# A change to a kernel

A Trainium2 kernel in Tile for eight cores. Each change is traced through the code before it is run; then its result is given, and at the end why.

## The inputs

From the reference program:

~~~python
kernel_name = 'mk_adaln_attn_ffn_d1_seqx_r8_ec3b6a'
~~~

The reference program's inputs, by name, type and shape, before any split over the cores:

~~~text
x: bfloat16 [8, 128, 256]
cond_2048: bfloat16 [8, 256]
L0_cond_coupling: bfloat16 [256, 256]
L0_cond_bias: bfloat16 [256]
L0_attn_qkv: bfloat16 [256, 768]
L0_attn_o_proj: bfloat16 [256, 256]
L0_attn_gamma: bfloat16 [256]
L0_attn_beta: bfloat16 [256]
L0_cond2_Wq: bfloat16 [16, 128, 8]
L0_cond2_Wk: bfloat16 [16, 128, 8]
L0_cond2_Wv: bfloat16 [16, 128, 8]
L0_cond2_Wo: bfloat16 [128, 128]
L0_ffn_w_gate_up: bfloat16 [2048, 256]
L0_ffn_w_down: bfloat16 [256, 1024]
~~~

## The kernel

This version passes the check below.

~~~python
import numpy as np
import ml_dtypes
import concourse.bass as bass
import concourse.tile as tile
from concourse import mybir
F32 = mybir.dt.float32
BF16 = mybir.dt.bfloat16
ALU = mybir.AluOpType
ACT = mybir.ActivationFunctionType
AX = mybir.AxisListType
T = 128
N = 256
H = 0.01
EPS = 0.08
AL = 0.7
BE = 0.8
KP = H * EPS
DQMAX = 0.02
QMAX = 17.0
CC = H**3 / 3.0
def _tables():
    x = KP * BE
    R = 1 - x + x**2 / 2 - x**3 / 6 + x**4 / 24
    w0 = (1 - R) / x
    ps = AL / BE
    t = np.arange(T)
    Rt = R**t
    S = np.zeros((T, T))
    for tp in range(1, T):
        S[0, tp] = w0 * R ** (tp - 1) / 2
        for j in range(1, tp):
            S[j, tp] = w0 * (R ** (tp - 1 - j) + R ** (tp - j)) / 2
        S[tp, tp] = w0 / 2
    I = np.eye(T)
    L1 = -KP * H * S
    L2 = (1 - x / 2) * L1 - (KP * H / 2) * I
    L4 = (1 - x) * L1 - KP * H * I
    L = np.stack([L1, L2, L4 + L1, -L1], axis=1)
    def hl(v):
        hi = v.astype(ml_dtypes.bfloat16).astype(np.float64)
        return hi, v - hi
    rows = np.zeros((6, 5, T))
    rows[0] = 1.0
    rows[1] = -1.0
    for v, f in ((0, None), (1, 0.0), (2, 0.0), (3, 0.5), (4, 1.0)):
        if f is None:
            rows[1, v] = -0.5
            continue
        uq = 1 - (1 - f * x) * Rt
        uo = -ps * uq
        if v == 1:
            uq = uq - KP * 0.6 * t
        rows[2, v], rows[3, v] = hl(uq)
        rows[4, v], rows[5, v] = hl(uo)
    rows = rows[[4, 5, 0, 1, 2, 3]]
    return rows.astype(ml_dtypes.bfloat16), L.astype(ml_dtypes.bfloat16)
def input_shard_spec():
    core = ("core_a", "core_b", "hbm")
    return {"x": (core, None, None), "cond_2048": (core, None)}
def kernel(tc, ins, outs):
    nc = tc.nc
    out = outs[0]
    V, S, G, PE = nc.vector, nc.scalar, nc.gpsimd, nc.tensor
    const_cm = tc.sbuf_pool(name="const", bufs=1)
    const = const_cm.__enter__()
    psum_cm = tc.psum_pool(name="psum", bufs=1)
    psum = psum_cm.__enter__()
    cnt = [0]
    def bank(shape, dt=F32, tag="sv", bufs=None):
        bufs = {"sv": 4, "pr": 3, "dm": 1}[tag]
        cnt[0] += 1
        w = 512 if dt == F32 else 1024
        t = psum.tile([128, w], dt, name=f"{tag}{cnt[0]}", tag=tag, bufs=bufs)
        n = int(np.prod(shape[1:]))
        v = t[0 : shape[0], 0:n]
        if len(shape) == 3:
            v = v.rearrange("p (a b) -> p a b", a=shape[1])
        return v
    def sb(shape, dt, name):
        return const.tile(shape, dt, name=name)
    rows_np, L_np = _tables()
    rows_d = nc.inline_tensor(rows_np, name="rows_tab")
    L_d = nc.inline_tensor(L_np, name="drift_tab")
    order = tc.manual_schedule()
    order.__enter__()
    rows = sb([128, N], BF16, "rows")
    xs = sb([128, N], BF16, "xs")
    Cn = sb([128, 2, N], BF16, "Cn")
    rtab = sb([128, 5, T], BF16, "rtab")
    L = sb([128, 4, T], BF16, "L")
    gb = sb([2, N], BF16, "gb")
    WT = sb([128, 6, N], BF16, "WT")
    Wop = sb([128, 2, N], BF16, "Wop")
    w2 = sb([128, 3, 8], BF16, "w2")
    Wo2 = sb([128, 128], BF16, "Wo2")
    hB = sb([128, N], BF16, "hB")
    WguT = sb([128, 2, 2048], BF16, "WguT")
    WdT = sb([128, 8, N], BF16, "WdT")
    cond = ins["cond_2048"]
    ident = sb([128, 128], BF16, "ident")
    V.memset(rows[:], 1.0)
    G.memset(rtab[:], 0.0)
    wide = sb([128, 512], BF16, "wide")
    V.memset(wide[:], 1.0)
    ones = wide[:, 0:128]
    nc.sync.dma_start(out=xs[:], in_=ins["x"][0])
    nc.scalar.dma_start(out=Cn[:], in_=ins["L0_cond_coupling"][:, :].rearrange("(a p) m -> p a m", p=128))
    nc.sync.dma_start(out=rows[3:6, :], in_=cond[0:1, :].broadcast_to([3, N]))
    nc.scalar.dma_start(out=rows[2:3, :], in_=ins["L0_cond_bias"][:].rearrange("(o n) -> o n", o=1))
    nc.sync.dma_start(out=rtab[0:6], in_=rows_d[:, :, :])
    nc.scalar.dma_start(out=L[:], in_=L_d[:, :, :])
    nc.sync.dma_start(out=gb[0:1, :], in_=ins["L0_attn_gamma"][:].rearrange("(o n) -> o n", o=1))
    nc.sync.dma_start(out=gb[1:2, :], in_=ins["L0_attn_beta"][:].rearrange("(o n) -> o n", o=1))
    nc.sync.dma_start(out=w2[:, 2, :], in_=ins["L0_cond2_Wv"][1])
    nc.sync.dma_start(out=Wo2[:], in_=ins["L0_cond2_Wo"][:, :])
    nc.sync.dma_start(out=Wop[:], in_=ins["L0_attn_o_proj"][:, :].rearrange("(a p) m -> p a m", p=128))
    nc.sync.dma_start(out=hB[:], in_=cond[0:1, :].broadcast_to([128, N]))
    nc.sync.dma_start(out=w2[:, 0, :], in_=ins["L0_cond2_Wq"][1])
    nc.sync.dma_start(out=w2[:, 1, :], in_=ins["L0_cond2_Wk"][1])
    nc.sync.dma_start_transpose(out=WT[:], in_=ins["L0_attn_qkv"][:, :])
    nc.sync.dma_start_transpose(out=WguT[:], in_=ins["L0_ffn_w_gate_up"][:, :])
    nc.sync.dma_start_transpose(out=WdT[:], in_=ins["L0_ffn_w_down"][:, :])
    G.memset(ident[:], 0.0)
    G.affine_select(out=ident[:], in_=ident[:], compare_op=ALU.not_equal, fill=1.0,
                    base=0, pattern=[[-1, 128]], channel_multiplier=1)
    gtab = sb([128, T], BF16, "gtab")
    G.memset(gtab[:], 0.0)
    for row, v in ((2, 1.0), (3, -0.5)):
        G.affine_select(out=gtab[:], in_=gtab[:], compare_op=ALU.not_equal, fill=v,
                        base=-row, pattern=[[0, T]], channel_multiplier=1)
    identn = sb([128, 128], BF16, "identn")
    cmask = sb([128, 128], BF16, "cmask")
    G.memset(identn[:], 0.0)
    G.affine_select(out=identn[:], in_=identn[:], compare_op=ALU.not_equal, fill=-1.0,
                    base=0, pattern=[[-1, 128]], channel_multiplier=1)
    Pc = sb([128, 2, N], BF16, "Pc")
    onesN = sb([128, 128], BF16, "onesN")
    V.memset(onesN[:], 1.0 / N)
    V.memset(Pc[:], -1.0 / N)
    hbias = sb([128, 1], F32, "hbias")
    V.memset(hbias[:], H)
    epsb = sb([128, 1], F32, "epsb")
    V.memset(epsb[:], 1e-5)
    for a in range(2):
        G.tensor_tensor(out=Pc[:, a, a * 128 : a * 128 + 128], in0=Pc[:, a, a * 128 : a * 128 + 128], in1=ident[:], op=ALU.add)
    G.memset(cmask[:], 0.0)
    G.affine_select(out=cmask[:], in_=cmask[:], compare_op=ALU.is_ge, fill=-1e30,
                    base=0, pattern=[[-1, 128]], channel_multiplier=1)
    pdm = bank([128, 512], tag="dm")
    def warm(n, w=128):
        for _ in range(n):
            PE.matmul(pdm[:, 0:w], ones, wide[:, 0:w], start=True, stop=True)
    warm(4, 512)
    warm(7)
    vT = sb([128, 2, 2], F32, "vT")
    pv = bank([128, 2, 8], tag="pr")
    for a in range(2):
        PE.matmul(pv[:, a, :], rows[:, a * 128 : a * 128 + 128], ident[:, 0:8], start=True, stop=True)
    warm(4)
    ps0 = []
    def x_mm(ps, a):
        PE.matmul(ps, xs[:, a * 128 : a * 128 + 128], ident[:], start=True, stop=False)
    def row_mm(ps, a, v):
        PE.matmul(ps, rows[:, a * 128 : a * 128 + 128], rtab[:, v, :], start=False, stop=False)
    for a in range(2):
        ps = bank([128, T])
        x_mm(ps, a)
        PE.matmul(ps, rows[:, a * 128 : a * 128 + 128], gtab[:], start=False, stop=True)
        ps0.append(ps)
    CT = sb([128, 2, N], BF16, "CT")
    pc = bank([128, 4, 128], BF16, tag="pr")
    for b in range(2):
        for a in range(2):
            PE.transpose(pc[:, b * 2 + a, :], Cn[:, a, b * 128 : b * 128 + 128], ident[:])
    Qs = [sb([128, 2, T + 1], F32, f"Qit{i}") for i in range(4)]
    z = sb([128, 2 * T + 2], F32, "z")
    s0 = sb([128, 2], F32, "s0")
    ag = sb([128, 2], F32, "ag")
    pq0 = pv[:, :, 3:4]
    S.activation(s0[:].rearrange("p (a o) -> p a o", o=1), pq0, ACT.Square)
    S.activation(ag[:], s0[:], ACT.Exp, scale=-H * 0.25)
    V.tensor_scalar(out=Qs[0][:, :, 0:1], in0=pq0, scalar1=1.0 / H, scalar2=None, op0=ALU.mult)
    V.tensor_copy(vT[:], pv[:, :, 2:4])
    q0 = vT[:, :, 1:2]
    for b in range(2):
        S.copy(CT[:, b, :].rearrange("p (a n) -> p a n", a=2), pc[:, 2 * b : 2 * b + 2, :])
    for a in range(2):
        V.tensor_tensor_scan(out=Qs[0][:, a, 1:], data0=ag[:, a : a + 1].broadcast_to([128, T]), data1=ps0[a],
                             initial=Qs[0][:, a, 0:1], op0=ALU.mult, op1=ALU.add)
    for Qt in Qs[1:]:
        G.tensor_scalar(out=Qt[:, :, 0:1], in0=q0, scalar1=1.0 / H, scalar2=None, op0=ALU.mult)
    vg = sb([128, 2, 2], F32, "vg")
    M = sb([128, 2, N], BF16, "M")
    VOw = sb([128, 2, N], BF16, "VOw")
    bB = sb([128, 2, 128], BF16, "bB")
    u = sb([128, 2, 128], BF16, "u")
    WvR = sb([128, 16, 8], BF16, "WvR")
    WvT = sb([128, 128], BF16, "WvT")
    Wvs = sb([128, 128], BF16, "Wvs")
    hf = sb([128, N], F32, "hf")
    Bm = sb([128, N], F32, "Bm")
    def p_gb():
        pg_ = bank([128, 2, 2], tag="pr")
        for a in range(2):
            PE.matmul(pg_[:, a, :], gb[0:2, a * 128 : a * 128 + 128], ident[0:2, 0:2], start=True, stop=True)
        V.tensor_copy(vg[:], pg_)
        G.tensor_copy(bB[:], vg[:, :, 1:2].broadcast_to([128, 2, 128]))
        G.tensor_copy(WvR[:], w2[:, 2:3, :].broadcast_to([128, 16, 8]))
    def p_m():
        pm = bank([128, 2, N], tag="pr")
        for a in range(2):
            for k in range(2):
                PE.matmul(pm[:, a, :], WT[:, k, a * 128 : a * 128 + 128], WT[:, 2 + k, :], start=(k == 0), stop=(k == 1))
        return lambda: S.mul(M[:], pm, 1.0 / 16.0)
    def p_vo():
        pm = bank([128, 2, N], tag="pr")
        for a in range(2):
            for k in range(2):
                PE.matmul(pm[:, a, :], WT[:, 4 + k, a * 128 : a * 128 + 128], Wop[:, k, :], start=(k == 0), stop=(k == 1))
        return lambda: S.copy(VOw[:], pm)
    def p_u():
        pu = bank([128, 2, 128], tag="pr")
        for m in range(2):
            for a in range(2):
                PE.matmul(pu[:, m, :], M[:, a, m * 128 : m * 128 + 128], bB[:, a, :], start=(a == 0), stop=(a == 1))
        return lambda: S.copy(u[:], pu)
    def p_wv():
        pt = bank([128, 128], BF16, tag="pr")
        PE.transpose(pt, WvR[:].rearrange("p g d -> p (g d)"), ident[:])
        return lambda: S.copy(WvT[:], pt)
    def p_wvs():
        pt = bank([128, 128], tag="pr")
        PE.matmul(pt, WvT[:], Wo2[:], start=True, stop=True)
        return lambda: S.copy(Wvs[:], pt)
    def p_bm():
        G.tensor_scalar(out=hf[:], in0=hB[:], scalar1=-1.0, scalar2=1.0, op0=ALU.mult, op1=ALU.add)
        G.tensor_scalar(out=Bm[:], in0=hf[:], scalar1=-1e30, scalar2=None, op0=ALU.mult)
    qT = {}
    def cast_T(Q, i):
        qb = sb([128, 2, T], BF16, f"qb{i}")
        G.tensor_copy(qb[:], Q[:, :, 0:T])
        return qb
    def pe_T(qb, i):
        pq = bank([128, 2, T], BF16, tag="pr")
        for a in range(2):
            PE.transpose(pq[:, a, :], qb[:, a, :], ident[:])
        qt = sb([128, 2, T], BF16, f"qT{i}")
        qT[i] = qt
        return lambda: S.copy(qt[:], pq)
    def drift_mm(ps, drift):
        for a in range(2):
            for i, l in drift:
                PE.matmul(ps[a], qT[i][:, a, :], L[:, l, :], start=False, stop=False)
    def pre(v):
        ps = [bank([128, T]) for _ in range(2)]
        for a in range(2):
            x_mm(ps[a], a)
            row_mm(ps[a], a, v)
        return ps
    def close_mm(ps, th, w, idm, between=lambda: None):
        for a in range(2):
            PE.matmul(ps[a], CT[:, 0, a * 128 : a * 128 + 128], th[:, 0, :], start=False, stop=False)
        between()
        PE.matmul(ps[0], idm[:], w[:, 0, :], start=False, stop=False)
        for a in range(2):
            PE.matmul(ps[a], CT[:, 1, a * 128 : a * 128 + 128], th[:, 1, :], start=False, stop=(a == 0))
        PE.matmul(ps[1], idm[:], w[:, 1, :], start=False, stop=True)
    ps = pre(1)
    pending = []
    for k in range(3):
        Q, Qn = Qs[k], Qs[k + 1]
        last = k == 2
        Qa = [Q[:, a, 0:T] for a in range(2)]
        sp = sb([128, 2, T], F32, f"spc{k}")
        th = sb([128, 2, T], BF16, f"thc{k}")
        w = sb([128, 2, T], BF16, f"wc{k}")
        A = sb([128, 2, T], F32, f"A{k}")
        if k:
            qb = cast_T(Q, k)
        S.activation(sp[:, 0, :], Qa[0], ACT.Square, scale=CC**0.5)
        S.activation(th[:, 0, :], Qa[0], ACT.Tanh, scale=H)
        S.activation(th[:, 1, :], Qa[1], ACT.Tanh, scale=H)
        V.scalar_tensor_tensor(out=w[:, 0, :], in0=sp[:, 0, :], scalar=2.0, in1=Qa[0], op0=ALU.mult, op1=ALU.mult)
        V.scalar_tensor_tensor(out=sp[:, 1, :], in0=Qa[1], scalar=CC, in1=Qa[1], op0=ALU.mult, op1=ALU.mult)
        S.activation(A[:, 0, :], sp[:, 0, :], ACT.Exp, scale=-3.0, bias=hbias[:])
        S.activation(A[:, 1, :], sp[:, 1, :], ACT.Exp, scale=-3.0, bias=hbias[:])
        V.scalar_tensor_tensor(out=w[:, 1, :], in0=sp[:, 1, :], scalar=2.0, in1=Qa[1], op0=ALU.mult, op1=ALU.mult)
        if last:
            E = sb([128, 2, T], F32, "E")
            for a in range(2):
                G.tensor_scalar(out=E[:, a, :], in0=sp[:, a, :], scalar1=-1.5, scalar2=1.0 + H / 2, op0=ALU.mult, op1=ALU.add)
            drift_mm(ps, [(1, 0)])
        close_mm(ps, th, w, ident)
        if k:
            e = pe_T(qb, k)
        nps = pre(1 if k == 0 else 2)
        if k:
            e()
        for e in pending:
            e()
        pending = []
        if k == 0:
            p_gb()
        if k == 1:
            pending.append(p_wv())
        d1 = ps
        if last:
            b = sb([128, 2, T], F32, "b")
            d1 = [b[:, a, :] for a in range(2)]
            for a in range(2):
                V.tensor_mul(d1[a], ps[a], E[:, a, :])
        for a in range(2):
            V.tensor_tensor_scan(out=Qn[:, a, 1:], data0=A[:, a, :], data1=d1[a], initial=Qn[:, a, 0:1],
                                 op0=ALU.mult, op1=ALU.add)
        ps = nps
        warm(10 if k == 0 else 6)
    Q = Qs[3]
    Qc = [Q[:, a, 0:T] for a in range(2)]
    Q1 = [Q[:, a, 1:] for a in range(2)]
    XA = sb([128, 2, T], F32, "XA")
    XB = sb([128, 2, T], F32, "XB")
    XC = sb([128, 2, T], F32, "XC")
    XD = sb([128, 2, T], F32, "XD")
    hQ = sb([128, 2, T], F32, "hQ")
    Ar = sb([128, 2, T], F32, "Ar")
    qb = cast_T(Q, 3)
    G.tensor_scalar(out=hQ[:], in0=Q[:, :, 1:], scalar1=H, scalar2=None, op0=ALU.mult)
    Qa = Qc
    for k in range(4):
        sp = sb([128, 2, T], F32, f"sr{k}")
        th = sb([128, 2, T], BF16, f"tr{k}")
        w = sb([128, 2, T], BF16, f"wr{k}")
        S.activation(th[:, 0, :], Qa[0], ACT.Tanh, scale=H)
        S.activation(sp[:, 1, :], Qa[1], ACT.Square, scale=CC**0.5)
        S.activation(th[:, 1, :], Qa[1], ACT.Tanh, scale=H)
        V.scalar_tensor_tensor(out=sp[:, 0, :], in0=Qa[0], scalar=CC, in1=Qa[0], op0=ALU.mult, op1=ALU.mult)
        for a in range(2):
            V.scalar_tensor_tensor(out=w[:, a, :], in0=sp[:, a, :], scalar=-H, in1=Qa[a], op0=ALU.add, op1=ALU.mult)
        if k == 0:
            drift_mm(ps, [(2, 0)])
        elif k == 1:
            drift_mm(ps, [(3, 1)])
        if k == 0:
            close_mm(ps, th, w, identn, lambda: pending.append(pe_T(qb, 3)))
            sr0 = sp
            nps = pre(3)
            for e in pending:
                e()
            V.scalar_tensor_tensor(out=XA[:], in0=Q[:, :, 1:], scalar=3.0, in1=Q[:, :, 0:T], op0=ALU.mult, op1=ALU.add)
            pending = [p_m()]
        else:
            close_mm(ps, th, w, identn)
        if k == 1:
            nps = pre(3)
            for e in pending:
                e()
            drift_mm(nps, [(3, 1)])
            for a in range(2):
                G.tensor_tensor(out=XB[:, a, :], in0=Q2[:, a, :], in1=XA[:, a, :], op=ALU.subtract)
            pending = [p_vo()]
        elif k == 2:
            nps = pre(4)
            for e in pending:
                e()
            drift_mm(nps, [(3, 2), (2, 3)])
            pending = [p_u()]
            V.scalar_tensor_tensor(out=XC[:, 0, :], in0=Q3[:, 0, :], scalar=2.0, in1=XB[:, 0, :], op0=ALU.mult, op1=ALU.add)
            for src in (XB, XC):
                G.tensor_tensor(out=XC[:, 1, :], in0=Q3[:, 1, :], in1=src[:, 1, :], op=ALU.add)
        if k < 3:
            Qx = sb([128, 2, T], F32, f"Q{k + 2}")
            for a in range(2):
                V.scalar_tensor_tensor(out=Qx[:, a, :], in0=ps[a], scalar=0.5 if k < 2 else 1.0, in1=Qc[a], op0=ALU.mult, op1=ALU.add)
            if k == 0:
                Q2 = Qx
            elif k == 1:
                Q3 = Qx
            else:
                Q4 = Qx
            Qa = [Qx[:, a, :] for a in range(2)]
            ps = nps
    for a in range(2):
        S.activation(Ar[:, a, :], sr0[:, a, :], ACT.Exp, scale=-3.0, bias=hbias[:])
    S.preload_act_table_set("natural_log_exp_and_others")
    for a in range(2):
        G.tensor_tensor(out=XD[:, a, :], in0=Q4[:, a, :], in1=XC[:, a, :], op=ALU.add)
    cb = sb([128, 2, T], BF16, "cb")
    dl = sb([128, 2, T], F32, "dl")
    r = sb([128, 2, T], F32, "r")
    for a in range(2):
        V.scalar_tensor_tensor(out=r[:, a, :], in0=ps[a], scalar=0.5, in1=XD[:, a, :], op0=ALU.mult, op1=ALU.add)
    for a in range(2):
        V.tensor_tensor_scan(out=dl[:, a, :], data0=Ar[:, a, :], data1=r[:, a, :], initial=0.0, op0=ALU.mult, op1=ALU.add)
    for a in range(2):
        V.scalar_tensor_tensor(out=cb[:, a, :], in0=dl[:, a, :], scalar=H / 3.0, in1=hQ[:, a, :], op0=ALU.mult, op1=ALU.add)
    p_bm()
    cnt_ = sb([128, 1], F32, "cnt")
    okb = sb([128, 1], BF16, "okb")
    bad = sb([1, 1], mybir.dt.int32, "bad")
    zz = sb([128, 2, 2 * T], F32, "zz")
    zj = sb([128, 2 * T + 2], BF16, "zj")
    S.activation(zz[:, 0, :], dl[:].rearrange("p a t -> p (a t)"), ACT.Square, scale=H / (3.0 * DQMAX))
    S.activation(z[:, 2 * T :].rearrange("p (a o) -> p a o", o=1), q0, ACT.Square, scale=1.0 / QMAX)
    zc = sb([128, 2 * T], F32, "zc")
    G.tensor_scalar(out=zc[:], in0=cb[:].rearrange("p a t -> p (a t)"), scalar1=1.0 / QMAX, scalar2=None, op0=ALU.mult)
    G.tensor_tensor(out=zz[:, 1, :], in0=zc[:], in1=zc[:], op=ALU.mult)
    G.tensor_tensor(out=z[:, 0 : 2 * T], in0=zz[:, 0, :], in1=zz[:, 1, :], op=ALU.add)
    def check_1():
        V.tensor_scalar(out=zj[:], in0=z[:], scalar1=1.0, scalar2=0.0, op0=ALU.is_le, op1=ALU.add, accum_out=cnt_[:])
    def check_2():
        V.tensor_scalar(out=okb[:], in0=cnt_[:], scalar1=float(2 * T + 2), scalar2=None, op0=ALU.not_equal)
    def check_3():
        pbad = bank([1, 1], tag="pr")
        PE.matmul(pbad, okb[:], ones[:, 0:1], start=True, stop=True)
        V.tensor_copy(bad[:], pbad)
    y = sb([128, N], BF16, "y")
    def post(cb, sfx):
        first = sfx == ""
        def sb_(shape, dt, name):
            return sb(shape, dt, name + sfx)
        x1 = sb_([128, N], F32, "x1")
        x1b = sb_([128, N], BF16, "x1b")
        c2 = sb_([128, 2, T], BF16, "c2")
        cg = sb_([128, 2, T], BF16, "cg")
        pcc = [bank([128, T]) for _ in range(2)]
        for a in range(2):
            for m in range(2):
                PE.matmul(pcc[m], Pc[:, a, m * 128 : m * 128 + 128], cb[:, a, :], start=(a == 0), stop=(a == 1))
        V.tensor_scalar(out=cg[:, 0, :], in0=pcc[0], scalar1=vg[:, 0, 0:1], scalar2=None, op0=ALU.mult)
        V.tensor_scalar(out=cg[:, 1, :], in0=pcc[1], scalar1=vg[:, 1, 0:1], scalar2=None, op0=ALU.mult)
        S.activation(c2[:, 1, :], pcc[1], ACT.Square)
        S.activation(c2[:, 0, :], pcc[0], ACT.Square)
        if first:
            for e in pending:
                e()
        if first:
            warm(4)
        prs = bank([128, N], tag="pr")
        PE.matmul(prs, ident[:], xs[:], start=True, stop=False)
        for a in range(2):
            PE.matmul(prs, bB[:, a, :], VOw[:, a, :], start=False, stop=False)
        Y = sb_([128, 2, T], BF16, "Y")
        py = [bank([128, T]) for _ in range(2)]
        for a in range(2):
            for m in range(2):
                PE.matmul(py[m], M[:, a, m * 128 : m * 128 + 128], cg[:, a, :], start=(a == 0), stop=(a == 1))
        V.tensor_copy(Y[:, 0, :], py[0])
        pvr = bank([128, T + 1], tag="pr")
        for a in range(2):
            PE.matmul(pvr[:, 0:T], onesN[:], c2[:, a, :], start=(a == 0), stop=(a == 1))
        for a in range(2):
            PE.matmul(pvr[:, T : T + 1], c2[:, a, :], onesN[:, 0:1], start=(a == 0), stop=(a == 1))
        V.tensor_copy(Y[:, 1, :], py[1])
        pur = bank([128, T], tag="sv")
        for a in range(2):
            PE.matmul(pur, u[:, a, :], cg[:, a, :], start=(a == 0), stop=(a == 1))
        psc = bank([128, T])
        PE.matmul(psc, ident[:], cmask[:], start=True, stop=False)
        for a in range(2):
            PE.matmul(psc, Y[:, a, :], cg[:, a, :], start=False, stop=(a == 1))
        pvo = bank([128, N], tag="pr")
        for a in range(2):
            PE.matmul(pvo, cg[:, a, :], VOw[:, a, :], start=(a == 0), stop=(a == 1))
        for a in range(2):
            PE.matmul(prs[:, a * 128 : a * 128 + 128], cb[:, a, :], ident[:], start=False, stop=(a == 1))
        lnv = sb_([128, T + 1], F32, "lnv")
        rbc = sb_([128, T + 1], F32, "rbc")
        S.activation(lnv[:], pvr, ACT.Ln, bias=epsb[:])
        S.activation(rbc[:], lnv[:], ACT.Exp, scale=-0.5)
        rb, rc = rbc[:, 0:T], rbc[:, T : T + 1]
        R = sb_([128, N], F32, "R")
        VO = sb_([128, N], BF16, "VO")
        S.activation(VO[:], pvo, ACT.Copy, scale=rc)
        if first:
            p_wvs()()
        S1 = sb_([128, T], F32, "S1")
        Us = sb_([128, T], F32, "Us")
        V.tensor_copy(Us[:], pur)
        V.scalar_tensor_tensor(out=S1[:], in0=psc, scalar=rc, in1=Us[:], op0=ALU.mult, op1=ALU.add)
        Sn = sb_([128, T], F32, "Sn")
        nm = sb_([128, 1], F32, "nm")
        mx = sb_([128, 1], F32, "mx")
        V.tensor_tensor_reduce(out=Sn[:], in0=S1[:], in1=rb, scale=1.0, scalar=-3e38, op0=ALU.mult, op1=ALU.max, accum_out=mx[:])
        V.tensor_scalar(out=nm[:], in0=mx[:], scalar1=-1.0, scalar2=None, op0=ALU.mult)
        den = sb_([128, 1], F32, "den")
        ex = sb_([128, T], BF16, "ex")
        S.activation(ex[:], Sn[:], ACT.Exp, bias=nm[:], accum_out=den[:])
        V.tensor_copy(R[:], prs)
        if first:
            check_1()
        rden = sb_([128, 1], F32, "rden")
        V.reciprocal(rden[:], den[:])
        pe_ = bank([128, T], BF16, tag="pr")
        if first:
            warm(18)
        PE.transpose(pe_, ex[:], ident[:])
        exT = sb_([128, T], BF16, "exT")
        V.tensor_copy(exT[:], pe_)
        if first:
            check_2()
            warm(5)
        po = bank([128, N])
        PE.matmul(po, exT[:], VO[:], start=True, stop=True)
        V.scalar_tensor_tensor(out=x1b[:], in0=po, scalar=rden[:], in1=R[:], op0=ALU.mult, op1=ALU.add)
        if first:
            warm(2)
            check_3()
            warm(8)
        hT = sb_([128, 2, 128], BF16, "hT")
        qTt = sb_([8, N], BF16, "qTt")
        kTt = sb_([8, N], BF16, "kTt")
        pk = bank([8, N])
        PE.matmul(pk, w2[:, 1, :], x1b[:], start=True, stop=True)
        pq = bank([8, N])
        PE.matmul(pq, w2[:, 0, :], x1b[:], start=True, stop=True)
        V.tensor_mul(kTt[:], pk, hB[0:8, :])
        S.mul(qTt[:], pq, 1.0 / (8.0**0.5))
        V.scalar_tensor_tensor(out=x1[:], in0=po, scalar=rden[:], in1=R[:], op0=ALU.mult, op1=ALU.add)
        VW = sb_([128, 2, 128], BF16, "VW")
        pvw = bank([128, 2, 128], tag="pr")
        for k in range(2):
            PE.matmul(pvw[:, k, :], x1b[:, k * 128 : k * 128 + 128], Wvs[:], start=True, stop=True)
        S.copy(VW[:], pvw)
        if first:
            warm(4)
        sc, ats = [], []
        for j in range(2):
            pS = bank([128, N])
            PE.matmul(pS, qTt[:, j * 128 : j * 128 + 128], kTt[:], start=True, stop=True)
            Sm = sb_([128, N], F32, f"Sm{j}")
            mj = sb_([128, 1], F32, f"mj{j}")
            V.tensor_tensor_reduce(out=Sm[:], in0=pS, in1=Bm[:], scale=-1.0, scalar=3e38, op0=ALU.add, op1=ALU.min, accum_out=mj[:])
            dj = sb_([128, 1], F32, f"dj{j}")
            at = sb_([128, N], BF16, f"at{j}")
            S.activation(at[:], Sm[:], ACT.Exp, scale=-1.0, bias=mj[:], accum_out=dj[:])
            ats.append((at, dj))
        if first:
            S.preload_act_table_set("silu_and_others")
            warm(16)
        hh = sb_([128, 8, 128], BF16, "hh")
        ss = [sb_([128, 1], F32, f"sc{j}") for j in range(2)]
        atT = [sb_([128, 2, 128], BF16, f"atT{j}") for j in range(2)]
        for j in range(2):
            at, dj = ats[j]
            V.reciprocal(ss[j][:], dj[:])
            V.tensor_mul(ss[j][:], ss[j][:], vT[:, j, 1:2])
            pat = bank([128, 2, 128], BF16, tag="pr")
            for k in range(2):
                PE.transpose(pat[:, k, :], at[:, k * 128 : k * 128 + 128], ident[:])
            V.tensor_copy(atT[j][:], pat)
            if first:
                warm(4)
        for j in range(2):
            ph = bank([128, 128], tag="sv")
            for k in range(2):
                PE.matmul(ph, atT[j][:, k, :], VW[:, k, :], start=(k == 0), stop=(k == 1))
            if first and j == 0:
                warm(4)
            V.tensor_scalar(out=hT[:, j, :], in0=ph, scalar1=ss[j][:], scalar2=None, op0=ALU.mult)
        if first:
            warm(5)
        pgu = {}
        def gu(g, j):
            if j == 0:
                pgu[g] = bank([128, 2, 128], tag="sv" if len(pgu) < 4 else "pr" if len(pgu) < 7 else "dm")
            for i in range(2):
                o = (g * 2 + i) * 128
                PE.matmul(pgu[g][:, i, :], WguT[:, j, o : o + 128], hT[:, j, :], start=(j == 0 and i == 0), stop=(j == 1 and i == 1))
        for g in (0, 4):
            gu(g, 0)
        for g in (0, 4):
            gu(g, 1)
        for g in (1, 5, 2, 6, 3, 7):
            gu(g, 0)
            gu(g, 1)
        sg = sb_([128, 8, 128], BF16, "sg")
        for g in range(4):
            S.activation(sg[:, 2 * g : 2 * g + 2, :], pgu[g], ACT.Silu)
            V.tensor_mul(hh[:, 2 * g : 2 * g + 2, :], sg[:, 2 * g : 2 * g + 2, :], pgu[g + 4])
        pd = bank([128, N], tag="sv")
        for i in range(8):
            PE.matmul(pd, hh[:, i, :], WdT[:, i, :], start=(i == 0), stop=(i == 7))
        V.tensor_add(y[:], pd, x1[:])
    def sequential():
        cs = sb([128, 2, T], BF16, "cs")
        DT = sb([128, 2, T], F32, "DTs")
        for a in range(2):
            ps = bank([128, T])
            PE.matmul(ps, xs[:, a * 128 : a * 128 + 128], ident[:], start=True, stop=True)
            V.tensor_scalar(out=DT[:, a, :], in0=ps, scalar1=vT[:, a, 0:1], scalar2=None, op0=ALU.add)
        q = sb([128, 2], F32, "q_s")
        p = sb([128, 2], F32, "p_s")
        V.tensor_copy(q[:], q0.rearrange("p a o -> p (a o)"))
        V.tensor_copy(p[:], q0.rearrange("p a o -> p (a o)"))
        v2 = lambda n, dt=F32: sb([128, 2], dt, n)
        th, t1, dq, dp, base, accq, accp, qn, pn = (
            [v2(f"th_s{i}", BF16) for i in range(4)], [v2(f"t1_s{i}") for i in range(4)],
            [v2(f"dq_s{i}") for i in range(4)], [v2(f"dp_s{i}") for i in range(4)],
            v2("base_s"), v2("accq_s"), v2("accp_s"), [v2(f"qn_s{i}") for i in range(3)], [v2(f"pn_s{i}") for i in range(3)])
        with tc.For_i(0, T) as i:
            V.tensor_copy(base[:], DT[:, :, bass.ds(i, 1)].rearrange("p a o -> p (a o)"))
            qs, pst = q, p
            for st in range(4):
                S.activation(th[st][:], qs[:], ACT.Tanh)
                pk = bank([128, 2])
                for a in range(2):
                    for k in range(2):
                        PE.matmul(pk[:, a : a + 1], CT[:, k, a * 128 : a * 128 + 128], th[st][:, k : k + 1],
                                  start=(k == 0), stop=(k == 1))
                t = t1[st]
                V.tensor_mul(t[:], qs[:], qs[:])
                V.tensor_scalar(out=t[:], in0=t[:], scalar1=-1.0 / 3.0, scalar2=1.0, op0=ALU.mult, op1=ALU.add)
                V.tensor_mul(t[:], t[:], qs[:])
                V.tensor_sub(t[:], t[:], pst[:])
                V.tensor_add(t[:], t[:], base[:])
                V.tensor_add(dq[st][:], t[:], pk)
                V.scalar_tensor_tensor(out=dp[st][:], in0=pst[:], scalar=-BE, in1=qs[:], op0=ALU.mult, op1=ALU.add)
                V.tensor_scalar(out=dp[st][:], in0=dp[st][:], scalar1=AL, scalar2=EPS, op0=ALU.add, op1=ALU.mult)
                w = 1.0 if st in (0, 3) else 2.0
                if st == 0:
                    V.tensor_copy(accq[:], dq[st][:])
                    V.tensor_copy(accp[:], dp[st][:])
                else:
                    V.scalar_tensor_tensor(out=accq[:], in0=dq[st][:], scalar=w, in1=accq[:], op0=ALU.mult, op1=ALU.add)
                    V.scalar_tensor_tensor(out=accp[:], in0=dp[st][:], scalar=w, in1=accp[:], op0=ALU.mult, op1=ALU.add)
                if st < 3:
                    c = H * 0.5 if st < 2 else H
                    V.scalar_tensor_tensor(out=qn[st][:], in0=dq[st][:], scalar=c, in1=q[:], op0=ALU.mult, op1=ALU.add)
                    V.scalar_tensor_tensor(out=pn[st][:], in0=dp[st][:], scalar=c, in1=p[:], op0=ALU.mult, op1=ALU.add)
                    qs, pst = qn[st], pn[st]
            for s_, a_ in ((q, accq), (p, accp)):
                V.scalar_tensor_tensor(out=s_[:], in0=a_[:], scalar=H / 6.0, in1=s_[:], op0=ALU.mult, op1=ALU.add)
                V.tensor_scalar(out=s_[:], in0=s_[:], scalar1=-20.0, scalar2=20.0, op0=ALU.max, op1=ALU.min)
            V.tensor_copy(cs[:, :, bass.ds(i, 1)].rearrange("p a o -> p (a o)"), q[:])
        return cs
    post(cb, "")
    every = sb([128, 8, N], BF16, "every")
    gather = tc.collective(replica_groups=[list(range(8))], shared_outs=[every[:]], sems=1)
    cc = gather.__enter__()
    flag = nc.values_load(bad[:], min_val=0, max_val=128)
    with tc.If(flag != 0, preferred_fallthrough_block=False):
        post(sequential(), "s")
    (recv,) = cc.sems
    inc = cc.remote_dma_broadcast_einops(every[:], y[:], remote_sem=recv, repeat="R p f -> S p R f")
    cc.wait_inc(recv, inc, acquire=[every[:]])
    gather.__exit__(None, None, None)
    nc.sync.dma_start(out=out[:, :, :].rearrange("r p f -> p r f"), in_=every[:])
    order.__exit__(None, None, None)
    psum_cm.__exit__(None, None, None)
    const_cm.__exit__(None, None, None)
~~~

## The check

Each version is built for the chip and then run in the instruction-level simulator with its race detector on. The run must end, and the outputs must be finite and agree with the reference within bounds. A version can fail by a data race, a semaphore race, a deadlock, NaN or inf, wrong values, a read of memory that it has not written, or a refusal by the build. The simulator fills memory that was never written with NaN and refuses most reads of bytes that still belong to an earlier tile. Tile gives a tile its slot at its first write; tiles of one tag take their slots in the order in which the code first writes them, while other ready work may be reordered; a deadlock over slots is found when the kernel is built.

## Change 1, to the kernel above

~~~diff
--- before.py
+++ after.py
@@ -3,6 +3,7 @@
 import concourse.bass as bass
 import concourse.tile as tile
 from concourse import mybir
+from concourse.libnrt import PhysicalAddress, get_dma_mask_from_physical, logical_to_physical_core_id
 F32 = mybir.dt.float32
 BF16 = mybir.dt.bfloat16
 ALU = mybir.AluOpType
@@ -640,11 +641,22 @@
     flag = nc.values_load(bad[:], min_val=0, max_val=128)
     with tc.If(flag != 0, preferred_fallthrough_block=False):
         post(sequential(), "s")
+    nc.sync.dma_start(out=out[0], in_=y[:])
     (recv,) = cc.sems
-    inc = cc.remote_dma_broadcast_einops(every[:], y[:], remote_sem=recv, repeat="R p f -> S p R f")
-    cc.wait_inc(recv, inc, acquire=[every[:]])
+    masks = lambda p, q: get_dma_mask_from_physical(p, q)
+    for arm in tc.SwitchCoreId([mybir.EngineType.Pool]):
+        rank = arm.logical % 8
+        first = arm.logical - rank
+        phys = [logical_to_physical_core_id(first + r_, arm.node_id_4, trn_type="TRN2") for r_ in range(8)]
+        if rank:
+            pa = PhysicalAddress.from_phys(phys[0], node_id=arm.node_id_4)
+            cc.remote_dma(every[:, rank, :], y[:], remote_sem=recv, pid=pa.pnc, routing_id=pa.rid,
+                          dma_engine_mask=masks(phys[rank], phys[0]))
+        else:
+            cc.wait_entry_barrier(synchronizes=[every[:]])
+            cc.wait_inc(recv, sum(bin(masks(p, phys[0])).count("1") for p in phys[1:]), acquire=[every[:]])
     gather.__exit__(None, None, None)
-    nc.sync.dma_start(out=out[:, :, :].rearrange("r p f -> p r f"), in_=every[:])
+    nc.sync.dma_start(out=out[1:8].rearrange("r p f -> p r f"), in_=every[:, 1:8, :])
     order.__exit__(None, None, None)
     psum_cm.__exit__(None, None, None)
     const_cm.__exit__(None, None, None)
~~~

### Trace

1. Hunks in the diff's order.
- The import adds `PhysicalAddress`, `get_dma_mask_from_physical` and `logical_to_physical_core_id`.
- `nc.sync.dma_start(out=out[0], in_=y[:])` is added after the `If`. It reads `y` and writes DRAM row 0.
- `remote_dma_broadcast_einops` and its `wait_inc` are removed.
- A `SwitchCoreId` on Pool is added. Arms with `rank` 1 to 7 send `y` to `every[:, rank, :]` on one core; arm 0 waits on the entry barrier and on `recv`.
- The final DMA now reads `every[:, 1:8, :]` and writes `out[1:8]`.
- Pool tags, PSUM banks and SBUF allocations do not change.

2. Shapes and space. `out` is viewed as `r p f`, so `out[0]` is [128, 256], as is `y`, which is [128, N] BF16. `out[1:8].rearrange("r p f -> p r f")` is [128, 7, 256], and `every[:, 1:8, :]` is [128, 7, 256]. `every[:, rank, :]` is [128, 256] against `y[:]`. The indices 1 to 7 stay inside the 8 slots. No tile is added. All shapes agree.

3. Does the new `out[0]` DMA read `y` early? `y` is written by `V.tensor_add(y[:], pd, x1[:])` in `post(cb, "")`, and again inside the `If` by `post(sequential(), "s")` if it is taken. The DMA stands after both in code, and Tile tracks the read after each write. The DMA is issued from sync with no dtype cast shown, so the Trainium skill's page on DMA allows it on the hardware path. The later Pool sends only read `y`, so two readers do not conflict. The row 0 and rows 1 to 7 writes into `out` are disjoint. This closes.

4. Can the count on core 0 be met too early? Arm 0 waits for the sum over p in `phys[1:]` of the popcount of `masks(p, phys[0])`. Sender `rank` passes `masks(phys[rank], phys[0])`, the same function with the same pair. First sender: `rank` 1 uses `phys[1]`, the first term of the sum. Middle: `rank` 4 uses `phys[4]`. Last: `rank` 7 uses `phys[7]`. The seven terms are all the senders.

The Trainium skill's page on DMA bandwidth and descriptors says that each participating engine posts its increment only after its own data, and that only the full count means landed. Here the wait asks for the full total over all seven transfers, so no subset of engines can satisfy it if each chosen engine adds one. That remote increment rule is inside the builder's helper and is not printed; both sides do use the same mask. No different set of increments reaches the same total.

5. Is core 0 able to hang? It sends nothing. Its arm calls `cc.wait_entry_barrier(synchronizes=[every[:]])`, then `wait_inc`. The senders' arms have no wait on `recv`. Core 0's wait depends on the seven sends, and those depend on their local `y` and on the entry signals of the collective. Nothing that core 0 does after its wait is needed by a sender. No cycle appears in the printed lines.

6. Does the final DMA on core 0 wait for the data? `wait_inc(..., acquire=[every[:]])` names the whole tile on Pool, and the sync DMA that reads `every[:, 1:8, :]` follows in code. The acquire is a tracked access, so the read waits for it. Slot 0 of `every` is never filled on core 0, and it is not read: `1:8` leaves it out. `out[0]` comes from `y`, which on core 0 is the right row. Core 0's output is complete.

7. Who writes `every[:, 1:8, :]` on cores 1 to 7? The old line broadcast each `y` to all eight cores, with `repeat="R p f -> S p R f"`, so every core held eight slots. In the new code each send has `pid=pa.pnc`, with `pa` built from `phys[0]`. Trip `rank` 1: the data goes to core 0 slot 1. Trip `rank` 4: core 0 slot 4. Trip `rank` 7: core 0 slot 7. No send names any other destination, and no memset of `every` exists anywhere in the kernel. On core 4, therefore, none of the bytes of `every` is written.

8. Is the final read guarded by rank? `nc.sync.dma_start(out=out[1:8]...` stands after `gather.__exit__`, outside the `for arm` loop. It runs on all eight cores. On core 4 it copies 7 × 256 unwritten elements per partition, which the simulator holds as NaN, into `out[1:8]`. `out[0]` there receives core 4's own `y`, where the old code put core 0's row.

9. Could those outputs go unused? The printed code has an `input_shard_spec` and no output specification. The old code filled the whole `out` on each core. Whether the check compares one core's `out` or all eight is not printed. If only core 0 is compared, steps 4 to 6 leave its result right, and the unguarded copy would matter only if the NaN read itself is caught.

10. Weighing. Core 0's path is sound in what is shown: full count, entry barrier, acquire, disjoint rows. On cores 1 to 7 the unguarded copy carries unwritten, NaN-filled bytes into an output on every schedule. Wrong finite values in `out[0]` on those cores come second to it. The forecast is NaN in the outputs of the seven sending cores, with considerable doubt, because a check that takes only core 0 would let the version through.

Verdict before the run: it produces NaN or inf (chance of passing: 45 in 100).

### Result

The version read memory that it had not written, or went out of bounds.

~~~text
concourse.bass_interp.WorkerFailure: Worker process crashed during simulation: 3 (exit code 1), 4 (exit code 1), 5 (exit code 1), 7 (exit code 1), 8 (exit code 1)
Worker 3 raised RuntimeError: Attempt to read data for sbuf tensor every_800 (id: 134) accessed memory that's uninitialized
(The other workers' errors are in this exception's `raised`, and on stderr.)
~~~

## Trying a fix

Steps 7 and 8 found this fault. Workers 3, 4, 5, 7 and 8 stop on uninitialized `every_800`, the tile `every`, since every send targets `phys[0]` while the copy to `out[1:8]` runs on all cores. The repair confines that copy to arm 0, behind its `wait_inc`.

~~~diff
--- before.py
+++ after.py
@@ -656,6 +656,6 @@
             cc.wait_entry_barrier(synchronizes=[every[:]])
             cc.wait_inc(recv, sum(bin(masks(p, phys[0])).count("1") for p in phys[1:]), acquire=[every[:]])
+            nc.gpsimd.dma_start(out=out[1:8].rearrange("r p f -> p r f"), in_=every[:, 1:8, :])
     gather.__exit__(None, None, None)
-    nc.sync.dma_start(out=out[1:8].rearrange("r p f -> p r f"), in_=every[:, 1:8, :])
     order.__exit__(None, None, None)
     psum_cm.__exit__(None, None, None)
~~~

Only core 0 then reads `every`, and the read waits for the count its own arm announces. The copy moves to the Pool queue because the switch covers Pool alone. No tile or slot is added. Remaining risks are a build refusal of a local DMA inside the open collective, a wrong remote count that the crash hid, and a check that also compares `out` on cores 1 to 7. A pass is more likely than not. Chance of passing: 70 in 100.

The patched version passed the check.

The run confirms that a copy of `every` confined to arm 0 passes; the patched version was not run on a chip. The patch cures the fault: no core reads bytes that nothing wrote. It gives up the copy's place on the `nc.sync` queue, and rows 1 to 7 of `out` stay unwritten on the other seven cores. That the remote increments equal the announced count on a chip is not shown separately.

## Why change 1 failed

The deciding rule, that a `dma_start` read of never-written SBUF memory is refused, comes from the check and the message. In the kernel before the change `remote_dma_broadcast_einops` with `"R p f -> S p R f"` filled all eight slots on every core, and the `wait_inc` that followed acquired them.

On a chip, the failing version would be expected to copy whatever bytes lay there into rows 1 to 7 of the seven cores' `out`, with core 0's result unchanged (not run).

The trace in hindsight. The cause was reached, in steps 7 and 8; the symptom was misnamed. Step 8's claim that the DMA copies the unwritten elements into `out[1:8]`, step 10's "carries unwritten, NaN-filled bytes into an output on every schedule" and "NaN in the outputs of the seven sending cores", and the verdict of NaN or inf are false for the run: the simulator refused the read, so nothing was carried to an output. Step 10's "a check that takes only core 0 would let the version through" is false as well, since the refusal does not depend on which outputs are compared. Step 1's "arm 0 waits on the entry barrier and on `recv`" is false for `recv`: `wait_inc` by default only declares the count, and the final DMA's read of `every` waits for it. Step 4 rested on increments inside an unprinted helper. The doubt in step 9 does not bear on the failure, which comes from the read itself; the patched version passes with rows 1 to 7 unwritten on the seven cores, so those rows evidently are not needed.

To carry over. When a broadcast to all cores becomes a send to one core, check each later read of the receive buffer that stands outside the per-core arms, and ask who writes those bytes on the cores that no longer receive.
